# A change to a kernel

A Trainium2 kernel in Tile for eight cores. Each change is traced through the code before it is run; then its result is given, and at the end why.

## The inputs

From the reference program:

~~~python
kernel_name = 'mk_seq_preln_d1_jaxref_r8_046dd5'
~~~

The reference program's inputs, by name, type and shape, before any split over the cores:

~~~text
L0_attn_hidden_states: bfloat16 [8, 512, 256]
L0_attn_q_w: bfloat16 [2048, 256]
L0_attn_q_b: bfloat16 [2048]
L0_attn_k_w: bfloat16 [2048, 256]
L0_attn_k_b: bfloat16 [2048]
L0_attn_v_w: bfloat16 [2048, 256]
L0_attn_v_b: bfloat16 [2048]
L0_attn_a_w: bfloat16 [16, 256]
L0_attn_a_b: bfloat16 [16]
L0_attn_b_w: bfloat16 [16, 256]
L0_attn_b_b: bfloat16 [16]
L0_attn_og_w: bfloat16 [2048, 256]
L0_attn_o_w: bfloat16 [256, 2048]
L0_attn_o_b: bfloat16 [256]
L0_ffn_w_fc: bfloat16 [640, 256]
L0_ffn_w_proj: bfloat16 [256, 640]
~~~

## The kernel

This version passes the check below.

~~~python
import concourse.bass as bass
import concourse.tile as tile
from concourse import mybir
from concourse.masks import make_identity
F32 = mybir.dt.float32
BF16 = mybir.dt.bfloat16
AF = mybir.ActivationFunctionType
ALU = mybir.AluOpType
NH, D, H, L = 16, 128, 256, 512
NT = L // 128
HF = 640
NF = HF // 128
BLOCKS = [(0, 2), (2, 2)]
LN_EPS = 1e-5
NORM_EPS2 = float(D) * 1e-24
def input_shard_spec():
    return {"L0_attn_hidden_states": (("core_a", "core_b", "hbm"), None, None)}
def kernel(tc, ins, outs):
    nc = tc.nc
    x_d = ins["L0_attn_hidden_states"][0]
    out_d = outs[0]
    import contextlib
    with contextlib.ExitStack() as es:
        cst = es.enter_context(tc.sbuf_pool(name="cst", bufs=1))
        wk = es.enter_context(tc.sbuf_pool(name="wk", bufs=4))
        ps = es.enter_context(tc.psum_pool(name="ps", bufs=6))
        psy = es.enter_context(tc.psum_pool(name="psy", bufs=2))
        dr = es.enter_context(tc.tile_pool(name="dr", bufs=1, space=bass.MemoryType.DRAM))
        def mm(shape, dtype=F32, name="mm"):
            return ps.tile(shape, dtype, tag="mm", name=name)
        xt = cst.tile([128, NT, H], BF16, name="xt")
        nc.sync.dma_start(out=xt[:], in_=x_d.rearrange("(t p) f -> p t f", p=128))
        qkb_row = cst.tile([32, D], BF16, name="qkb_row")
        nc.scalar.dma_start(out=qkb_row[0:16, :], in_=ins["L0_attn_q_b"][:].rearrange("(h d) -> h d", d=D))
        nc.scalar.dma_start(out=qkb_row[16:32, :], in_=ins["L0_attn_k_b"][:].rearrange("(h d) -> h d", d=D))
        vb = cst.tile([128, NH * D], BF16, name="vb")
        nc.scalar.dma_start(out=vb[:], in_=ins["L0_attn_v_b"][:].partition_broadcast(128))
        ob = cst.tile([128, H], BF16, name="ob")
        nc.scalar.dma_start(out=ob[:], in_=ins["L0_attn_o_b"][:].partition_broadcast(128))
        bb = cst.tile([128, NH], BF16, name="bb")
        nc.scalar.dma_start(out=bb[:], in_=ins["L0_attn_b_b"][:].partition_broadcast(128))
        wT = {}
        for nm in ("q", "k", "v", "og"):
            wT[nm] = cst.tile([128, 2, NH * D], BF16, name=f"w{nm}T")
        bwT = cst.tile([128, 2, NH], BF16, name="bwT")
        owT = cst.tile([128, NH, H], BF16, name="owT")
        fcT = cst.tile([128, 2, HF], BF16, name="fcT")
        pjT = cst.tile([128, NF, H], BF16, name="pjT")
        def wload(nm, g):
            sl = slice(g * 512, (g + 1) * 512)
            nc.sync.dma_start_transpose(out=wT[nm][:, :, sl], in_=ins[f"L0_attn_{nm}_w"][sl, :])
        for g in range(4):
            wload("q", g)
            wload("k", g)
        nc.sync.dma_start_transpose(out=bwT[:], in_=ins["L0_attn_b_w"][:, :])
        for g in range(4):
            wload("v", g)
            wload("og", g)
            if g == 0:
                nc.sync.dma_start_transpose(out=owT[:], in_=ins["L0_attn_o_w"][:, :])
        nc.sync.dma_start_transpose(out=fcT[:], in_=ins["L0_ffn_w_fc"][:, :])
        nc.sync.dma_start_transpose(out=pjT[:], in_=ins["L0_ffn_w_proj"][:, :])
        ident = cst.tile([128, 128], BF16, name="ident")
        make_identity(nc, ident[:])
        ones_c = cst.tile([128, 1], BF16, name="ones_c")
        nc.vector.memset(ones_c[:], 1.0)
        ones_f = cst.tile([128, 128], F32, name="ones_f")
        nc.vector.memset(ones_f[:], 1.0)
        eps_t = cst.tile([128, 1], F32, name="eps_t")
        nc.vector.memset(eps_t[:], LN_EPS)
        mask = cst.tile([128, 128], BF16, name="mask")
        nc.gpsimd.memset(mask[:], 1.0)
        nc.gpsimd.affine_select(out=mask[:], in_=mask[:], compare_op=ALU.is_ge, fill=0.0, base=0,
                                pattern=[[1, 128]], channel_multiplier=-1)
        nc.gpsimd.memset(mask[0:64, 64:128], 0.0)
        wz = cst.tile([128, 512], BF16, name="wz")
        nc.vector.memset(wz[:], 0.0)
        wps = mm([128, 512], name="warm")
        for _ in range(11):
            nc.tensor.matmul(wps[:], lhsT=wz[:, 0:128], rhs=wz[:], start=True, stop=True)
        def rsqrt_newton(v, n):
            I32 = mybir.dt.int32
            w = wk.tile([128, n], F32, name="nw")
            nc.vector.tensor_scalar(w[:], v, LN_EPS, None, ALU.add)
            y = wk.tile([128, n], F32, name="ny")
            ti = wk.tile([128, n], I32, name="nt")
            nc.vector.tensor_scalar(ti[:], w[:].bitcast(I32), 1, None, ALU.arith_shift_right)
            nc.vector.tensor_scalar(y[:].bitcast(I32), ti[:], -1.0, 1597463007.0, ALU.mult, ALU.add)
            a = wk.tile([128, n], F32, name="na")
            for _ in range(3):
                nc.vector.tensor_tensor(a[:], y[:], y[:], ALU.mult)
                nc.vector.scalar_tensor_tensor(a[:], a[:], -0.5, w[:], ALU.mult, ALU.mult)
                nc.vector.scalar_tensor_tensor(y[:], a[:], 1.5, y[:], ALU.add, ALU.mult)
            return y
        def layernorm_T(src, tiles, dstT, nm, newton=False):
            n = len(tiles)
            mv = wk.tile([128, n, 2], F32, name=f"mv{nm}")
            rs = wk.tile([128, n], F32, name=f"rs{nm}")
            nb = wk.tile([128, n], F32, name=f"nb{nm}")
            for i, t in enumerate(tiles):
                st = wk.tile([128, 6], F32, name=f"st{nm}")
                nc.vector.bn_stats(out=st[:], in_=src(t))
                nc.vector.bn_aggr(out=mv[:, i, :], in_=st[:])
                if not newton:
                    nc.scalar.activation(rs[:, i:i + 1], mv[:, i, 1:2], AF.Sqrt, bias=eps_t[:])
                    nc.vector.reciprocal(rs[:, i:i + 1], rs[:, i:i + 1])
            if newton:
                rs = rsqrt_newton(mv[:, :, 1], n)
            for i, t in enumerate(tiles):
                hs = wk.tile([128, H], BF16, name=f"hs{nm}")
                if i % 2 == 0:
                    nc.vector.tensor_scalar(hs[:], src(t), mv[:, i, 0:1], rs[:, i:i + 1], ALU.subtract, ALU.mult)
                else:
                    nc.vector.scalar_tensor_tensor(nb[:, i:i + 1], mv[:, i, 0:1], -1.0, rs[:, i:i + 1],
                                                   ALU.mult, ALU.mult)
                    nc.scalar.activation(hs[:], src(t), AF.Identity, scale=rs[:, i:i + 1], bias=nb[:, i:i + 1])
                tp = mm([128, 2, 128], BF16, name=f"tp{nm}")
                for kb in range(2):
                    nc.tensor.transpose(tp[:, kb, :], hs[:, kb * 128:(kb + 1) * 128], ident[:])
                dst = dstT[:, :, t * 128:(t + 1) * 128]
                if i % 2 == 0:
                    nc.scalar.copy(dst, tp[:])
                else:
                    nc.vector.tensor_copy(dst, tp[:])
        hsT = cst.tile([128, 2, L], BF16, name="hsT")
        layernorm_T(lambda t: xt[:, t, :], list(range(NT)), hsT, "1")
        bps = mm([128, 32], BF16, name="bps")
        nc.tensor.transpose(bps[:], qkb_row[:], ident[0:32, 0:32])
        qkb = cst.tile([128, 32], F32, name="qkb")
        nc.vector.tensor_copy(qkb[:], bps[:])
        qT = cst.tile([128, NH, L], BF16, name="qT")
        kT = cst.tile([128, NH, L], BF16, name="kT")
        ssq = psy.tile([128, 4, 2, 4, NT], F32, name="ssq", tag="y")
        rn = cst.tile([128, 4, 2, 4, NT], F32, name="rn")
        rqd = dr.tile([64, 128], BF16, name="rqd")
        rqbc = cst.tile([128, NH * L], BF16, name="rqbc")
        def qk_head(h):
            for j, (nm, dst) in enumerate((("q", qT), ("k", kT))):
                p = mm([128, L], name="qk")
                for kb in range(2):
                    nc.tensor.matmul(p[:], lhsT=wT[nm][:, kb, h * D:(h + 1) * D], rhs=hsT[:, kb, :],
                                     start=kb == 0, stop=kb == 1)
                bias = qkb[:, j * 16 + h:j * 16 + h + 1]
                if j == 1 and h % 3 == 2:
                    nc.vector.tensor_scalar(dst[:, h, :], p[:], bias, None, ALU.add)
                else:
                    nc.scalar.activation(dst[:, h, :], p[:], AF.Identity, bias=bias)
                sq = wk.tile([128, L], BF16, name=f"sq{j}")
                eng = nc.gpsimd if j == 0 else nc.vector
                eng.tensor_tensor(sq[:], dst[:, h, :], dst[:, h, :], ALU.mult)
                for t in range(NT):
                    nc.tensor.matmul(ssq[:, h // 4, j, h % 4, t:t + 1], lhsT=sq[:, t * 128:(t + 1) * 128],
                                     rhs=ones_c[:], start=True, stop=True)
        def norms(g):
            r = rn[:, g, :, :, :].rearrange("p a h t -> p (a h t)")
            nc.vector.tensor_scalar(r, ssq[:, g, :, :, :].rearrange("p a h t -> p (a h t)"), NORM_EPS2, None, ALU.max)
            nc.scalar.activation(r, r, AF.Sqrt)
            nc.vector.reciprocal(r, r)
            rqb = wk.tile([128, 16], BF16, name="rqb")
            nc.vector.tensor_copy(rqb[:], rn[:, g, 0, :, :].rearrange("p h t -> p (h t)"))
            rqp = mm([16, 128], BF16, name="rqp")
            nc.tensor.transpose(rqp[:], rqb[:], ident[:])
            rqs = wk.tile([16, 128], BF16, name="rqs")
            nc.vector.tensor_copy(rqs[:], rqp[:])
            nc.sync.dma_start(out=rqd[g * 16:(g + 1) * 16, :], in_=rqs[:])
            sl = slice(g * 4 * L, (g + 1) * 4 * L)
            src = rqd[g * 16:(g + 1) * 16, :].rearrange("a b -> (a b)")
            nc.sync.dma_start(out=rqbc[:, sl], in_=src.partition_broadcast(128))
        for g in range(4):
            for h in range(g * 4, g * 4 + 4):
                qk_head(h)
            norms(g)
        bp = mm([128, NT, NH], name="bp")
        for t in range(NT):
            for kb in range(2):
                nc.tensor.matmul(bp[:, t, :], lhsT=hsT[:, kb, t * 128:(t + 1) * 128], rhs=bwT[:, kb, :],
                                 start=kb == 0, stop=kb == 1)
        bz = cst.tile([128, NT, NH], F32, name="bz")
        nc.vector.tensor_tensor(bz[:], bp[:], bb[:].unsqueeze(1).to_broadcast([128, NT, NH]), ALU.add)
        beta = cst.tile([128, NH, NT], F32, name="beta")
        nc.scalar.activation(beta[:].rearrange("p h t -> p t h"), bz[:], AF.Softplus)
        rkb = cst.tile([128, NH, NT], F32, name="rkb")
        for g in range(4):
            nc.vector.tensor_tensor(rkb[:, g * 4:(g + 1) * 4, :], rn[:, g, 1, :, :], beta[:, g * 4:(g + 1) * 4, :],
                                    ALU.mult)
        def ternarize(w, nm):
            wf = w[:].rearrange("p a b -> p (a b)")
            n = wf.shape[1]
            a = cst.tile([128, 1], F32, name=f"ab{nm}")
            nc.vector.tensor_reduce(a[:], wf, mybir.AxisListType.X, ALU.add, apply_absolute_value=True)
            p = mm([128, 1], name=f"abp{nm}")
            nc.tensor.matmul(p[:], lhsT=ones_f[:], rhs=a[:], start=True, stop=True)
            m = cst.tile([128, 1], F32, name=f"mean{nm}")
            nc.vector.tensor_scalar(m[:], p[:], 1.0 / (n * 128), 1e-5, ALU.mult, ALU.max)
            th = cst.tile([128, 2], F32, name=f"th{nm}")
            nc.vector.tensor_scalar(th[:, 0:1], m[:], 0.7, None, ALU.mult)
            nc.vector.tensor_scalar(th[:, 1:2], m[:], -0.7, None, ALU.mult)
            lo = cst.tile([128, n], BF16, name=f"lo{nm}")
            nc.vector.tensor_scalar(lo[:], wf, th[:, 1:2], None, ALU.is_lt)
            nc.vector.scalar_tensor_tensor(wf, wf, th[:, 0:1], lo[:], ALU.is_gt, ALU.subtract)
            return m
        m1 = ternarize(fcT, "fc")
        m2 = ternarize(pjT, "pj")
        fsc = cst.tile([128, 1], F32, name="fsc")
        nc.vector.tensor_tensor(fsc[:], m1[:], m1[:], ALU.mult)
        nc.vector.tensor_tensor(fsc[:], fsc[:], m2[:], ALU.mult)
        xo = cst.tile([128, NT, H], F32, name="xo")
        nc.gpsimd.tensor_tensor(xo[:], xt[:], ob[:].unsqueeze(1).to_broadcast([128, NT, H]), ALU.add)
        fin = cst.tile([128, NT, H], BF16, name="fin")
        hs2T = cst.tile([128, 2, L], BF16, name="hs2T")
        x1 = cst.tile([128, NT, H], F32, name="x1")
        def block(t0, nt):
            N = nt * 128
            ts = slice(t0 * 128, t0 * 128 + N)
            y = psy.tile([128, nt, H], F32, name="y", tag="y")
            vs = {}
            for g in range(4):
                for t in range(t0, t0 + nt):
                    p = mm([128, 512], name="v")
                    for kb in range(2):
                        nc.tensor.matmul(p[:], lhsT=hsT[:, kb, t * 128:(t + 1) * 128],
                                         rhs=wT["v"][:, kb, g * 512:(g + 1) * 512], start=kb == 0, stop=kb == 1)
                    v = wk.tile([128, 512], BF16, name="v_sb", bufs=6)
                    nc.vector.tensor_tensor(v[:], p[:], vb[:, g * 512:(g + 1) * 512], ALU.add)
                    vs[g, t] = v
                for h in range(g * 4, g * 4 + 4):
                    gp = mm([128, N], name="g")
                    for kb in range(2):
                        nc.tensor.matmul(gp[:], lhsT=wT["og"][:, kb, h * D:(h + 1) * D], rhs=hsT[:, kb, ts],
                                         start=kb == 0, stop=kb == 1)
                    gs = wk.tile([128, N], BF16, name="gs")
                    nc.scalar.activation(gs[:], gp[:], AF.Silu)
                    gr = wk.tile([128, N], BF16, name="gr")
                    nc.gpsimd.tensor_tensor(gr[:], gs[:], rqbc[:, h * L + t0 * 128:h * L + t0 * 128 + N], ALU.mult)
                    sp = mm([128, nt, 128], name="s")
                    sc = wk.tile([128, nt, 128], BF16, name="sc")
                    pt = wk.tile([128, nt, 128], BF16, name="pt")
                    for i in range(nt):
                        t = t0 + i
                        tsl = slice(t * 128, (t + 1) * 128)
                        nc.tensor.matmul(sp[:, i, :], lhsT=kT[:, h, tsl], rhs=qT[:, h, tsl], start=True, stop=True)
                    for i in range(nt):
                        t = t0 + i
                        nc.scalar.activation(sc[:, i, :], sp[:, i, :], AF.Copy, scale=rkb[:, h, t:t + 1])
                    nc.vector.tensor_tensor(pt[:], sc[:], mask[:].unsqueeze(1).to_broadcast([128, nt, 128]), ALU.mult)
                    op = mm([128, N], name="o")
                    for i in range(nt):
                        nc.tensor.matmul(op[:, i * 128:(i + 1) * 128], lhsT=vs[g, t0 + i][:, (h % 4) * D:(h % 4 + 1) * D],
                                         rhs=pt[:, i, :], start=True, stop=True)
                    go = wk.tile([128, N], BF16, name="go")
                    nc.vector.tensor_tensor(go[:], op[:], gr[:], ALU.mult)
                    for i in range(nt):
                        nc.tensor.matmul(y[:, i, :], lhsT=go[:, i * 128:(i + 1) * 128], rhs=owT[:, h, :],
                                         start=h == 0 and i == 0, stop=h == NH - 1, skip_group_check=True)
            nc.vector.tensor_tensor(x1[:, t0:t0 + nt, :], y[:], xo[:, t0:t0 + nt, :], ALU.add)
            tiles = list(range(t0, t0 + nt))
            layernorm_T(lambda t: x1[:, t, :], tiles, hs2T, "2", newton=t0 + nt < NT)
            f = wk.tile([128, NF, N], BF16, name="f", bufs=2)
            for c in range(NF):
                fp = mm([128, N], name="fc")
                for kb in range(2):
                    nc.tensor.matmul(fp[:], lhsT=fcT[:, kb, c * 128:(c + 1) * 128], rhs=hs2T[:, kb, ts],
                                     start=kb == 0, stop=kb == 1)
                r = wk.tile([128, N], BF16, name="r")
                nc.scalar.activation(r[:], fp[:], AF.Relu)
                nc.vector.tensor_tensor(f[:, c, :], r[:], r[:], ALU.mult)
            for i, t in enumerate(tiles):
                pp = mm([128, H], name="pj")
                for c in range(NF):
                    nc.tensor.matmul(pp[:], lhsT=f[:, c, i * 128:(i + 1) * 128], rhs=pjT[:, c, :],
                                     start=c == 0, stop=c == NF - 1)
                nc.vector.scalar_tensor_tensor(fin[:, t, :], pp[:], fsc[:], x1[:, t, :], ALU.mult, ALU.add)
        for t0, nt in BLOCKS:
            block(t0, nt)
        every = cst.tile([128, 8, NT * H], BF16, name="every")
        with tc.collective(replica_groups=[list(range(8))], shared_outs=[every[:]], sems=1) as cc:
            (recv,) = cc.sems
            cc.remote_dma_broadcast_einops(every[:], fin[:].rearrange("p t f -> p (t f)"), remote_sem=recv,
                                           repeat="R p f -> S p R f")
            cc.wait_inc(recv, 16, acquire=[every[:]])
        for r in range(8):
            eng = nc.sync if r % 2 == 0 else nc.scalar
            eng.dma_start(out=out_d[r].rearrange("(t p) f -> p t f", p=128),
                          in_=every[:, r, :].rearrange("p (t f) -> p t f", t=NT))
~~~

## The check

Each version is built for the chip and then run in the instruction-level simulator with its race detector on. The run must end, and the outputs must be finite and agree with the reference within bounds. A version can fail by a data race, a semaphore race, a deadlock, NaN or inf, wrong values, a read of memory that it has not written, or a refusal by the build. The simulator fills memory that was never written with NaN and refuses most reads of bytes that still belong to an earlier tile. Tile gives a tile its slot at its first write; tiles of one tag take their slots in the order in which the code first writes them, while other ready work may be reordered; a deadlock over slots is found when the kernel is built.

## Change 1, to the kernel above

~~~diff
--- before.py
+++ after.py
@@ -28,6 +28,8 @@
         dr = es.enter_context(tc.tile_pool(name="dr", bufs=1, space=bass.MemoryType.DRAM))
         def mm(shape, dtype=F32, name="mm"):
             return ps.tile(shape, dtype, tag="mm", name=name)
+        ET = mybir.EngineType
+        es.enter_context(tc.manual_schedule(engines={ET.PE, ET.Activation, ET.DVE, ET.Pool}))
         xt = cst.tile([128, NT, H], BF16, name="xt")
         nc.sync.dma_start(out=xt[:], in_=x_d.rearrange("(t p) f -> p t f", p=128))
         qkb_row = cst.tile([32, D], BF16, name="qkb_row")
@@ -53,13 +55,13 @@
             wload("q", g)
             wload("k", g)
         nc.sync.dma_start_transpose(out=bwT[:], in_=ins["L0_attn_b_w"][:, :])
+        nc.sync.dma_start_transpose(out=fcT[:], in_=ins["L0_ffn_w_fc"][:, :])
+        nc.sync.dma_start_transpose(out=pjT[:], in_=ins["L0_ffn_w_proj"][:, :])
         for g in range(4):
             wload("v", g)
             wload("og", g)
             if g == 0:
                 nc.sync.dma_start_transpose(out=owT[:], in_=ins["L0_attn_o_w"][:, :])
-        nc.sync.dma_start_transpose(out=fcT[:], in_=ins["L0_ffn_w_fc"][:, :])
-        nc.sync.dma_start_transpose(out=pjT[:], in_=ins["L0_ffn_w_proj"][:, :])
         ident = cst.tile([128, 128], BF16, name="ident")
         make_identity(nc, ident[:])
         ones_c = cst.tile([128, 1], BF16, name="ones_c")
@@ -134,7 +136,8 @@
         rn = cst.tile([128, 4, 2, 4, NT], F32, name="rn")
         rqd = dr.tile([64, 128], BF16, name="rqd")
         rqbc = cst.tile([128, NH * L], BF16, name="rqbc")
-        def qk_head(h):
+        sqs = {}
+        def qk_proj(h):
             for j, (nm, dst) in enumerate((("q", qT), ("k", kT))):
                 p = mm([128, L], name="qk")
                 for kb in range(2):
@@ -148,14 +151,19 @@
                 sq = wk.tile([128, L], BF16, name=f"sq{j}")
                 eng = nc.gpsimd if j == 0 else nc.vector
                 eng.tensor_tensor(sq[:], dst[:, h, :], dst[:, h, :], ALU.mult)
+                sqs[h, j] = sq
+        def qk_sums(h):
+            for j in range(2):
+                sq = sqs.pop((h, j))
                 for t in range(NT):
                     nc.tensor.matmul(ssq[:, h // 4, j, h % 4, t:t + 1], lhsT=sq[:, t * 128:(t + 1) * 128],
                                      rhs=ones_c[:], start=True, stop=True)
-        def norms(g):
+        def norms_a(g):
             r = rn[:, g, :, :, :].rearrange("p a h t -> p (a h t)")
             nc.vector.tensor_scalar(r, ssq[:, g, :, :, :].rearrange("p a h t -> p (a h t)"), NORM_EPS2, None, ALU.max)
             nc.scalar.activation(r, r, AF.Sqrt)
             nc.vector.reciprocal(r, r)
+        def norms_b(g):
             rqb = wk.tile([128, 16], BF16, name="rqb")
             nc.vector.tensor_copy(rqb[:], rn[:, g, 0, :, :].rearrange("p h t -> p (h t)"))
             rqp = mm([16, 128], BF16, name="rqp")
@@ -166,30 +174,25 @@
             sl = slice(g * 4 * L, (g + 1) * 4 * L)
             src = rqd[g * 16:(g + 1) * 16, :].rearrange("a b -> (a b)")
             nc.sync.dma_start(out=rqbc[:, sl], in_=src.partition_broadcast(128))
-        for g in range(4):
-            for h in range(g * 4, g * 4 + 4):
-                qk_head(h)
-            norms(g)
-        bp = mm([128, NT, NH], name="bp")
-        for t in range(NT):
-            for kb in range(2):
-                nc.tensor.matmul(bp[:, t, :], lhsT=hsT[:, kb, t * 128:(t + 1) * 128], rhs=bwT[:, kb, :],
-                                 start=kb == 0, stop=kb == 1)
         bz = cst.tile([128, NT, NH], F32, name="bz")
-        nc.vector.tensor_tensor(bz[:], bp[:], bb[:].unsqueeze(1).to_broadcast([128, NT, NH]), ALU.add)
-        beta = cst.tile([128, NH, NT], F32, name="beta")
-        nc.scalar.activation(beta[:].rearrange("p h t -> p t h"), bz[:], AF.Softplus)
-        rkb = cst.tile([128, NH, NT], F32, name="rkb")
-        for g in range(4):
-            nc.vector.tensor_tensor(rkb[:, g * 4:(g + 1) * 4, :], rn[:, g, 1, :, :], beta[:, g * 4:(g + 1) * 4, :],
-                                    ALU.mult)
-        def ternarize(w, nm):
+        def beta_logits():
+            bp = mm([128, NT, NH], name="bp")
+            for t in range(NT):
+                for kb in range(2):
+                    nc.tensor.matmul(bp[:, t, :], lhsT=hsT[:, kb, t * 128:(t + 1) * 128], rhs=bwT[:, kb, :],
+                                     start=kb == 0, stop=kb == 1)
+            nc.vector.tensor_tensor(bz[:], bp[:], bb[:].unsqueeze(1).to_broadcast([128, NT, NH]), ALU.add)
+        tern = {}
+        def tern_a(w, nm):
+            wf = w[:].rearrange("p a b -> p (a b)")
+            a = cst.tile([128, 1], F32, name=f"ab{nm}")
+            nc.vector.tensor_reduce(a[:], wf, mybir.AxisListType.X, ALU.add, apply_absolute_value=True)
+            tern[nm] = a
+        def tern_b(w, nm):
             wf = w[:].rearrange("p a b -> p (a b)")
             n = wf.shape[1]
-            a = cst.tile([128, 1], F32, name=f"ab{nm}")
-            nc.vector.tensor_reduce(a[:], wf, mybir.AxisListType.X, ALU.add, apply_absolute_value=True)
             p = mm([128, 1], name=f"abp{nm}")
-            nc.tensor.matmul(p[:], lhsT=ones_f[:], rhs=a[:], start=True, stop=True)
+            nc.tensor.matmul(p[:], lhsT=ones_f[:], rhs=tern[nm][:], start=True, stop=True)
             m = cst.tile([128, 1], F32, name=f"mean{nm}")
             nc.vector.tensor_scalar(m[:], p[:], 1.0 / (n * 128), 1e-5, ALU.mult, ALU.max)
             th = cst.tile([128, 2], F32, name=f"th{nm}")
@@ -198,87 +201,181 @@
             lo = cst.tile([128, n], BF16, name=f"lo{nm}")
             nc.vector.tensor_scalar(lo[:], wf, th[:, 1:2], None, ALU.is_lt)
             nc.vector.scalar_tensor_tensor(wf, wf, th[:, 0:1], lo[:], ALU.is_gt, ALU.subtract)
-            return m
-        m1 = ternarize(fcT, "fc")
-        m2 = ternarize(pjT, "pj")
+            tern[nm] = m
+        for h in range(NH + 3):
+            if h < NH:
+                qk_proj(h)
+            if 2 <= h < NH + 2:
+                qk_sums(h - 2)
+                if (h - 2) % 4 == 3:
+                    norms_a((h - 2) // 4)
+            if h >= 6 and (h - 3) % 4 == 3:
+                norms_b((h - 3) // 4)
+            if h == 8:
+                tern_a(fcT, "fc")
+                beta_logits()
+            if h == 9:
+                tern_b(fcT, "fc")
+            if h == 10:
+                tern_a(pjT, "pj")
+            if h == 11:
+                tern_b(pjT, "pj")
         fsc = cst.tile([128, 1], F32, name="fsc")
-        nc.vector.tensor_tensor(fsc[:], m1[:], m1[:], ALU.mult)
-        nc.vector.tensor_tensor(fsc[:], fsc[:], m2[:], ALU.mult)
         xo = cst.tile([128, NT, H], F32, name="xo")
-        nc.gpsimd.tensor_tensor(xo[:], xt[:], ob[:].unsqueeze(1).to_broadcast([128, NT, H]), ALU.add)
         fin = cst.tile([128, NT, H], BF16, name="fin")
         hs2T = cst.tile([128, 2, L], BF16, name="hs2T")
         x1 = cst.tile([128, NT, H], F32, name="x1")
-        def block(t0, nt):
+        beta = cst.tile([128, NH, NT], F32, name="beta")
+        rkb = cst.tile([128, NH, NT], F32, name="rkb")
+        def betas():
+            nc.scalar.activation(beta[:].rearrange("p h t -> p t h"), bz[:], AF.Softplus)
+        def rkbs():
+            for g in range(4):
+                nc.vector.tensor_tensor(rkb[:, g * 4:(g + 1) * 4, :], rn[:, g, 1, :, :],
+                                        beta[:, g * 4:(g + 1) * 4, :], ALU.mult)
+        items = [(b, h) for b in range(len(BLOCKS)) for h in range(NH)]
+        vs, st2, ys = {}, {}, {}
+        vlist = [(b, g, t) for b, (t0, nt) in enumerate(BLOCKS) for g in range(4) for t in range(t0, t0 + nt)]
+        def v_piece(b, g, t):
+            p = mm([128, 512], name="v")
+            for kb in range(2):
+                nc.tensor.matmul(p[:], lhsT=hsT[:, kb, t * 128:(t + 1) * 128],
+                                 rhs=wT["v"][:, kb, g * 512:(g + 1) * 512], start=kb == 0, stop=kb == 1)
+            v = wk.tile([128, 512], BF16, name="v_sb", bufs=8)
+            nc.vector.tensor_tensor(v[:], p[:], vb[:, g * 512:(g + 1) * 512], ALU.add)
+            vs[g, t] = v
+        def stage_gs_pe(k):
+            b, h = items[k]
+            t0, nt = BLOCKS[b]
             N = nt * 128
-            ts = slice(t0 * 128, t0 * 128 + N)
-            y = psy.tile([128, nt, H], F32, name="y", tag="y")
-            vs = {}
-            for g in range(4):
-                for t in range(t0, t0 + nt):
-                    p = mm([128, 512], name="v")
-                    for kb in range(2):
-                        nc.tensor.matmul(p[:], lhsT=hsT[:, kb, t * 128:(t + 1) * 128],
-                                         rhs=wT["v"][:, kb, g * 512:(g + 1) * 512], start=kb == 0, stop=kb == 1)
-                    v = wk.tile([128, 512], BF16, name="v_sb", bufs=6)
-                    nc.vector.tensor_tensor(v[:], p[:], vb[:, g * 512:(g + 1) * 512], ALU.add)
-                    vs[g, t] = v
-                for h in range(g * 4, g * 4 + 4):
-                    gp = mm([128, N], name="g")
-                    for kb in range(2):
-                        nc.tensor.matmul(gp[:], lhsT=wT["og"][:, kb, h * D:(h + 1) * D], rhs=hsT[:, kb, ts],
-                                         start=kb == 0, stop=kb == 1)
-                    gs = wk.tile([128, N], BF16, name="gs")
-                    nc.scalar.activation(gs[:], gp[:], AF.Silu)
-                    gr = wk.tile([128, N], BF16, name="gr")
-                    nc.gpsimd.tensor_tensor(gr[:], gs[:], rqbc[:, h * L + t0 * 128:h * L + t0 * 128 + N], ALU.mult)
-                    sp = mm([128, nt, 128], name="s")
-                    sc = wk.tile([128, nt, 128], BF16, name="sc")
-                    pt = wk.tile([128, nt, 128], BF16, name="pt")
-                    for i in range(nt):
-                        t = t0 + i
-                        tsl = slice(t * 128, (t + 1) * 128)
-                        nc.tensor.matmul(sp[:, i, :], lhsT=kT[:, h, tsl], rhs=qT[:, h, tsl], start=True, stop=True)
-                    for i in range(nt):
-                        t = t0 + i
-                        nc.scalar.activation(sc[:, i, :], sp[:, i, :], AF.Copy, scale=rkb[:, h, t:t + 1])
-                    nc.vector.tensor_tensor(pt[:], sc[:], mask[:].unsqueeze(1).to_broadcast([128, nt, 128]), ALU.mult)
-                    op = mm([128, N], name="o")
-                    for i in range(nt):
-                        nc.tensor.matmul(op[:, i * 128:(i + 1) * 128], lhsT=vs[g, t0 + i][:, (h % 4) * D:(h % 4 + 1) * D],
-                                         rhs=pt[:, i, :], start=True, stop=True)
-                    go = wk.tile([128, N], BF16, name="go")
-                    nc.vector.tensor_tensor(go[:], op[:], gr[:], ALU.mult)
-                    for i in range(nt):
-                        nc.tensor.matmul(y[:, i, :], lhsT=go[:, i * 128:(i + 1) * 128], rhs=owT[:, h, :],
-                                         start=h == 0 and i == 0, stop=h == NH - 1, skip_group_check=True)
-            nc.vector.tensor_tensor(x1[:, t0:t0 + nt, :], y[:], xo[:, t0:t0 + nt, :], ALU.add)
-            tiles = list(range(t0, t0 + nt))
-            layernorm_T(lambda t: x1[:, t, :], tiles, hs2T, "2", newton=t0 + nt < NT)
-            f = wk.tile([128, NF, N], BF16, name="f", bufs=2)
+            gsp = mm([128, 2, N], name="gs")
+            for kb in range(2):
+                nc.tensor.matmul(gsp[:, 0, :], lhsT=wT["og"][:, kb, h * D:(h + 1) * D],
+                                 rhs=hsT[:, kb, t0 * 128:t0 * 128 + N], start=kb == 0, stop=kb == 1)
+            for i in range(nt):
+                tsl = slice((t0 + i) * 128, (t0 + i + 1) * 128)
+                nc.tensor.matmul(gsp[:, 1, i * 128:(i + 1) * 128], lhsT=kT[:, h, tsl], rhs=qT[:, h, tsl],
+                                 start=True, stop=True)
+            gs = wk.tile([128, N], BF16, name="gsb")
+            nc.scalar.activation(gs[:], gsp[:, 0, :], AF.Silu)
+            sc = wk.tile([128, nt, 128], BF16, name="sc")
+            for i in range(nt):
+                nc.scalar.activation(sc[:, i, :], gsp[:, 1, i * 128:(i + 1) * 128], AF.Copy,
+                                     scale=rkb[:, h, t0 + i:t0 + i + 1])
+            gr = wk.tile([128, N], BF16, name="gr")
+            nc.gpsimd.tensor_tensor(gr[:], gs[:], rqbc[:, h * L + t0 * 128:h * L + t0 * 128 + N], ALU.mult)
+            st2[k] = (sc, gr)
+        def stage_pt(k):
+            b, h = items[k]
+            t0, nt = BLOCKS[b]
+            sc, gr = st2[k]
+            pt = wk.tile([128, nt, 128], BF16, name="pt")
+            nc.vector.tensor_tensor(pt[:], sc[:], mask[:].unsqueeze(1).to_broadcast([128, nt, 128]), ALU.mult)
+            st2[k] = (pt, gr)
+        def stage_pv(k):
+            b, h = items[k]
+            t0, nt = BLOCKS[b]
+            N = nt * 128
+            pt, gr = st2[k]
+            op = mm([128, N], name="o")
+            for i in range(nt):
+                nc.tensor.matmul(op[:, i * 128:(i + 1) * 128],
+                                 lhsT=vs[h // 4, t0 + i][:, (h % 4) * D:(h % 4 + 1) * D],
+                                 rhs=pt[:, i, :], start=True, stop=True)
+            go = wk.tile([128, N], BF16, name="go")
+            nc.vector.tensor_tensor(go[:], op[:], gr[:], ALU.mult)
+            st2[k] = go
+        def stage_y(k):
+            b, h = items[k]
+            t0, nt = BLOCKS[b]
+            go = st2.pop(k)
+            if h == 0:
+                ys[b] = psy.tile([128, nt, H], F32, name="y", tag="y")
+            for i in range(nt):
+                nc.tensor.matmul(ys[b][:, i, :], lhsT=go[:, i * 128:(i + 1) * 128], rhs=owT[:, h, :],
+                                 start=h == 0 and i == 0, stop=h == NH - 1, skip_group_check=True)
+        fts = {}
+        def ffn_x1(b):
+            t0, nt = BLOCKS[b]
+            nc.vector.tensor_tensor(x1[:, t0:t0 + nt, :], ys[b][:], xo[:, t0:t0 + nt, :], ALU.add)
+        def ffn_ln(b, newton):
+            t0, nt = BLOCKS[b]
+            layernorm_T(lambda t: x1[:, t, :], list(range(t0, t0 + nt)), hs2T, "2", newton=newton)
+        def ffn_fc(b, c):
+            t0, nt = BLOCKS[b]
+            N = nt * 128
+            if c == 0:
+                fts[b] = wk.tile([128, NF, N], BF16, name="f", bufs=2)
+            fp = mm([128, N], name="fc")
+            for kb in range(2):
+                nc.tensor.matmul(fp[:], lhsT=fcT[:, kb, c * 128:(c + 1) * 128],
+                                 rhs=hs2T[:, kb, t0 * 128:t0 * 128 + N], start=kb == 0, stop=kb == 1)
+            r = wk.tile([128, N], BF16, name="r")
+            nc.scalar.activation(r[:], fp[:], AF.Relu)
+            nc.vector.tensor_tensor(fts[b][:, c, :], r[:], r[:], ALU.mult)
+        def ffn_pj(b, i):
+            t0, nt = BLOCKS[b]
+            t = t0 + i
+            pp = mm([128, H], name="pj")
             for c in range(NF):
-                fp = mm([128, N], name="fc")
-                for kb in range(2):
-                    nc.tensor.matmul(fp[:], lhsT=fcT[:, kb, c * 128:(c + 1) * 128], rhs=hs2T[:, kb, ts],
-                                     start=kb == 0, stop=kb == 1)
-                r = wk.tile([128, N], BF16, name="r")
-                nc.scalar.activation(r[:], fp[:], AF.Relu)
-                nc.vector.tensor_tensor(f[:, c, :], r[:], r[:], ALU.mult)
-            for i, t in enumerate(tiles):
-                pp = mm([128, H], name="pj")
-                for c in range(NF):
-                    nc.tensor.matmul(pp[:], lhsT=f[:, c, i * 128:(i + 1) * 128], rhs=pjT[:, c, :],
-                                     start=c == 0, stop=c == NF - 1)
-                nc.vector.scalar_tensor_tensor(fin[:, t, :], pp[:], fsc[:], x1[:, t, :], ALU.mult, ALU.add)
-        for t0, nt in BLOCKS:
-            block(t0, nt)
-        every = cst.tile([128, 8, NT * H], BF16, name="every")
-        with tc.collective(replica_groups=[list(range(8))], shared_outs=[every[:]], sems=1) as cc:
-            (recv,) = cc.sems
-            cc.remote_dma_broadcast_einops(every[:], fin[:].rearrange("p t f -> p (t f)"), remote_sem=recv,
-                                           repeat="R p f -> S p R f")
-            cc.wait_inc(recv, 16, acquire=[every[:]])
-        for r in range(8):
-            eng = nc.sync if r % 2 == 0 else nc.scalar
-            eng.dma_start(out=out_d[r].rearrange("(t p) f -> p t f", p=128),
-                          in_=every[:, r, :].rearrange("p (t f) -> p t f", t=NT))
+                nc.tensor.matmul(pp[:], lhsT=fts[b][:, c, i * 128:(i + 1) * 128], rhs=pjT[:, c, :],
+                                 start=c == 0, stop=c == NF - 1)
+            nc.vector.scalar_tensor_tensor(fin[:, t, :], pp[:], fsc[:], x1[:, t, :], ALU.mult, ALU.add)
+        every = cst.tile([128, NT, 8, H], BF16, name="every")
+        vq = list(vlist)
+        v_piece(*vq.pop(0))
+        v_piece(*vq.pop(0))
+        betas()
+        rkbs()
+        stage_gs_pe(0)
+        v_piece(*vq.pop(0))
+        stage_gs_pe(1)
+        stage_pt(0)
+        v_piece(*vq.pop(0))
+        nc.gpsimd.tensor_tensor(xo[:], xt[:], ob[:].unsqueeze(1).to_broadcast([128, NT, H]), ALU.add)
+        nc.vector.tensor_tensor(fsc[:], tern["fc"][:], tern["fc"][:], ALU.mult)
+        nc.vector.tensor_tensor(fsc[:], fsc[:], tern["pj"][:], ALU.mult)
+        nk = len(items)
+        done_v = 4
+        for k in range(nk + 1):
+            if k < nk:
+                stage_pv(k)
+            if k + 2 < nk:
+                stage_gs_pe(k + 2)
+            if 1 <= k:
+                stage_y(k - 1)
+            if k + 1 < nk:
+                stage_pt(k + 1)
+            b, h = items[min(k, nk - 1)]
+            want = (b * NH + h + 8) // 4 * BLOCKS[0][1]
+            if vq and (k % 2 == 0) and done_v < want + BLOCKS[0][1]:
+                v_piece(*vq.pop(0))
+                done_v += 1
+            j = k - NH
+            if j == 1:
+                ffn_x1(0)
+            if j == 2:
+                ffn_ln(0, True)
+            if 4 <= j < 4 + NF:
+                ffn_fc(0, j - 4)
+            if 10 <= j < 10 + BLOCKS[0][1]:
+                ffn_pj(0, j - 10)
+        b = len(BLOCKS) - 1
+        ffn_x1(b)
+        ffn_ln(b, False)
+        for c in range(NF):
+            ffn_fc(b, c)
+        for i in range(BLOCKS[b][1]):
+            ffn_pj(b, i)
+        for b, (t0, nt) in enumerate(BLOCKS):
+            with tc.collective(replica_groups=[list(range(8))], shared_outs=[every[:]], sems=1) as cc:
+                (recv,) = cc.sems
+                ev = every[:, t0:t0 + nt, :, :]
+                for i in range(nt):
+                    cc.remote_dma_broadcast_einops(every[:, t0 + i, :, :], fin[:, t0 + i, :], remote_sem=recv,
+                                                   repeat="R p f -> S p R f")
+                cc.wait_inc(recv, 16 * nt, acquire=[ev])
+            for i in range(nt):
+                t = t0 + i
+                nc.sync.dma_start(out=out_d[:, t * 128:(t + 1) * 128, :].rearrange("r p f -> p r f"),
+                                  in_=every[:, t, :, :])
~~~

### Trace

1. The diff, in order.
   - `tc.manual_schedule` over PE, Activation, DVE and Pool: program order on those engines. SP is left out.
   - The `fcT` and `pjT` transposes move ahead of the v and og loads.
   - `qk_head` splits into `qk_proj` and `qk_sums` (tags `sq0`, `sq1`, 4 slots each). `norms` splits into `norms_a` and `norms_b`.
   - The beta logits become a function and `ternarize` splits into `tern_a` and `tern_b`, called inside a 19-trip loop.
   - `block` becomes the stages `stage_gs_pe`, `stage_pt`, `stage_pv`, `stage_y` plus FFN pieces. `v_sb` goes from 6 to 8 slots. Tiles g and s merge into one `gsp` [128,2,256] F32.
   - `every` becomes [128, NT, 8, H]. There are two collectives with two broadcasts each, and the output goes by token tile.

2. Can the fixed order starve the `sq` slots? At trip h the code runs `qk_proj(h)` and then `qk_sums(h - 2)`. At h=4, `sq0` reuses the slot of head 0, whose sums were traced at h=2. At most three are live against four slots. The last trips are h=16 with sums(14), h=17 with sums(15), and h=18 with no sums. All 16 heads are covered and `sqs.pop` finds each key.

3. Norms. `norms_a(g)` fires when h-2 = 4g+3, so h = 5, 9, 13, 17. `norms_b(g)` fires at h = 6, 10, 14, 18, and `range(NH + 3)` ends at 18. Each b part follows its a part, and all of `rn` and `rqbc` have writers before `stage_gs_pe(0)`. `ssq` receives later groups' matmuls while DVE reads an earlier group in the same bank. Tile's same-bank tracking serializes PE and DVE there. Each column is a single `start=True, stop=True` result; the Trainium skill's PSUM page states that first_mm clears written-bits and not data, so finished columns survive.

4. Ternary weights. `tern_a(fcT)` runs at h=8, `tern_b(fcT)` at 9, and the `pjT` pair at 10 and 11. `tern[nm]` holds `a` until `tern_b` reads it in the matmul, and only then is it set to `m`. `fsc` is computed after both. `fcT` is rewritten in place before any `ffn_fc`. DVE waits at h=8 for the `fcT` transpose, which waits on no compute, so that wait ends. `bz` is written at h=8, `betas()` reads it after the loop, and `rkbs()` follows before `stage_gs_pe(0)` reads `rkb`.

5. `gsp` holds 2*256*4 = 2048 bytes, one bank. The gate group goes kb=0 start, kb=1 stop, and then the score matmuls start in the other half. Does their start spoil the gate sum? The gate group is already closed and nothing adds to it later, so clearing the bits costs nothing. Score columns i=0 and i=1 are disjoint single matmuls. `ps` 6 banks plus `psy` 2 banks make 8.

6. PSUM slots under fixed order. Every `mm` tile is written and fully read inside the function that makes it, so the tile six positions earlier is always finished earlier in program order. `wps` has no reader at all and ends with its matmuls. Tag y has two slots: `ssq`, then `ys[0]` at `stage_y(0)` (k=1), then `ys[1]` at `stage_y(16)` (k=17). The last needs `ssq` free, and its final read is `norms_a(3)`. No cycle forms.

7. The v pieces. Four are traced before the loop. At k=0 `want` is 4 and 4<6 gives piece 4; k=2: 5<6, piece 5; k=4: `want` 6, piece 6; k=8: piece 8. So piece n comes at k = 2(n-4), the last (15) at k=22. Group G is needed at pv(4G) and is written at k=4G-8 and 4G-6. Piece 8 takes the slot of piece 0, last read at pv(3), before k=8. In general the old group's last read is k=4G-13. Keys `vs[g, t]` do not collide, because blocks have different t.

8. Pipeline tags. Trip k runs pv(k), gs(k+2), y(k-1), pt(k+1). First trips: gs(0), gs(1) and pt(0) precede the loop; k=0 does pv(0), gs(2), pt(1). `gr(k)` lives from trip k-2 to k, three of four slots. `sc`, `pt` and `go` live shorter. A middle trip, k=16, is pv(16), gs(18), y(15), pt(17). The last, k=32, does only y(31). `st2[k]` is (sc, gr), then (pt, gr), then go, in that order.

9. The y bank accumulates across trips, with `start=h == 0 and i == 0` only. The first start clears the bank's bits, and i=1 at h=0 then overwrites; nothing else writes that bank in between. k=17 runs `ffn_x1(0)` after y(15) at k=16, and `xo` was written before the loop. LN is at k=18, fc at k=20 to 24, pj at k=26 and 27, all within 33 trips. Block 1 follows the loop.

10. Operands: Pool ops (`sq0`, `gr`, `xo`) read and write SBUF only. DVE ops keep one PSUM input each (`go`: op; x1: ys; v: p). SBUF growth is mainly 2 KiB for `v_sb`; `every` keeps 16 KiB.

11. Collective. `every[:, t, :, :]` is [128, 8, 256], matching p R f, and `fin[:, t, :]` is p f. Formerly one broadcast met a wait of 16; now two per collective and `wait_inc(recv, 16 * nt)` = 32. Can 32 arrive with one broadcast incomplete? Two broadcasts from all cores sum to exactly 32, so only the full set meets it. Tile t lands in its own slice, and the output DMA reads that slice after the acquire.

12. The second collective shares `every[:]` again while output DMAs may still read tiles 0 and 1. Its writes go to tiles 2 and 3 only, bytes disjoint from those reads. `shared_outs` names the whole tile, so dependency tracking sees those reads and at worst waits for them, and the reads need nothing from the second collective. The handshake and the choice of semaphore for the second `sems=1` lie in unseen library lines. The first collective acquires only half of what it shares; no printed line forbids that.

13. Output: `out_d[:, t*128:(t+1)*128, :]` rearranged to p r f is [128, 8, 256], matching `every[:, t, :, :]`. t = 0 to 3 covers all 512 rows.

14. Weighing. No printed line leads to a fault. The riskiest new access is the second collective's remote write into `every`; `acquire=[ev]` with 16 * nt increments guards its readers, and disjoint tiles guard the earlier output reads. The remaining doubt is the partial acquire of a whole shared tile. The forecast is a pass.

Verdict before the run: it passes the check (chance of passing: 77 in 100).

### Result

The version passed the check.

## Why change 1 passed

A near version read memory that it had not written, or went out of bounds:

~~~text
concourse.bass_interp.WorkerFailure: Worker process crashed during simulation: 1 (exit code 1), 2 (exit code 1), 3 (exit code 1), 4 (exit code 1), 5 (exit code 1), 6 (exit code 1), 7 (exit code 1), 8 (exit code 1)
Worker 1 raised RuntimeError: Attempt to read data for sbuf tensor rqbc_237 (id: 41) accessed memory that's uninitialized
(The other workers' errors are in this exception's `raised`, and on stderr.)
~~~

From that version to this one:

~~~diff
--- before.py
+++ after.py
@@ -203,8 +203,8 @@
             nc.vector.scalar_tensor_tensor(wf, wf, th[:, 0:1], lo[:], ALU.is_gt, ALU.subtract)
             tern[nm] = m
-        for h in range(NH + 2):
+        for h in range(NH + 3):
             if h < NH:
                 qk_proj(h)
-            if h >= 2:
+            if 2 <= h < NH + 2:
                 qk_sums(h - 2)
                 if (h - 2) % 4 == 3:
~~~

The easiest place to break was the tail of the projection loop. `norms_b` lags `norms_a` by one trip: it runs when `h >= 6 and (h - 3) % 4 == 3`, so at h = 6, 10, 14 and 18. The last call, `norms_b(3)`, exists only if h reaches 18. `range(NH + 3)` ends at 18, so it does.

The near version had `range(NH + 2)`, ending at 17. `norms_a(3)` still ran at 17, but `norms_b(3)` never did. Its slice of `rqbc`, `slice(g * 4 * L, (g + 1) * 4 * L)` with g = 3, columns 6144 to 8191, had no writer. The read is the Pool multiply in `stage_gs_pe`, at `rqbc[:, h * L + t0 * 128:h * L + t0 * 128 + N]`, first for head 12. The message names `rqbc_237` as uninitialized; it does not print the reading instruction, but that multiply is the only line in the kernel that reads `rqbc`.

The longer range also needs `2 <= h < NH + 2`: with the old `h >= 2`, trip 18 would call `qk_sums(16)`, whose keys `sqs` never held (not run).

The deciding rule comes from the code and the message: every SBUF slice that a multiply like this one reads must have a write traced before it. No semaphore can stand in for a DMA never issued. The starting kernel was protected by calling `norms(g)` for g = 0 to 3 directly.

The trace in hindsight. The forecast was right. Step 3 decided it: it listed `norms_b` at 6, 10, 14 and 18, noted the range ends at 18, and concluded that all of `rqbc` has writers. Step 2 covered the companion guard, that `sqs.pop` finds every key.

Step 8's "three of four slots" holds as an upper bound. In the code `stage_pv(k)` reads `gr(k)` before `stage_gs_pe(k + 2)` writes another, so at most two are pending in program order. The read is on DVE and the write on Pool, though, and Pool may write `gr(k + 2)` while DVE has yet to read `gr(k)`, so three can be live. The four slots suffice.

Step 12 rested on unseen library lines for the second collective's semaphore and its sharing of all of `every`. The pass settles that the build and this simulator run accept it, and nothing about the chip. The count of 32 in step 11 agrees with eight senders adding 2 each over two broadcasts.

To carry over. When a loop is software-pipelined with lagged stages, compute the last trip at which each stage must fire, check that the range reaches it, and check that the other stages are guarded on the extra trips.
